# A change to a kernel

A Trainium2 kernel in Tile for eight cores. Each change is traced through the code before it is run; then its result is given, and at the end why.

## The inputs

From the reference program:

~~~python
kernel_name = 'mk_seq_postln_d1_jaxref_r8_92af12'
~~~

The reference program's inputs, by name, type and shape, before any split over the cores:

~~~text
L0_attn_x: bfloat16 [8, 1024, 128]
L0_attn_gamma: bfloat16 [128]
L0_attn_beta: bfloat16 [128]
L0_attn_f_in_w: bfloat16 [512, 128]
L0_attn_f_conv_w: bfloat16 [256, 1, 4]
L0_attn_f_conv_b: bfloat16 [256]
L0_attn_f_xproj_w: bfloat16 [40, 256]
L0_attn_f_dt_w: bfloat16 [256, 8]
L0_attn_f_dt_b: bfloat16 [256]
L0_attn_f_A_log: bfloat16 [256, 16]
L0_attn_f_D: bfloat16 [256]
L0_attn_f_out_w: bfloat16 [128, 256]
L0_attn_b_in_w: bfloat16 [512, 128]
L0_attn_b_conv_w: bfloat16 [256, 1, 4]
L0_attn_b_conv_b: bfloat16 [256]
L0_attn_b_xproj_w: bfloat16 [40, 256]
L0_attn_b_dt_w: bfloat16 [256, 8]
L0_attn_b_dt_b: bfloat16 [256]
L0_attn_b_A_log: bfloat16 [256, 16]
L0_attn_b_D: bfloat16 [256]
L0_attn_b_out_w: bfloat16 [128, 256]
L0_ffn_Wg: bfloat16 [128, 8]
L0_ffn_bg: bfloat16 [8]
L0_ffn_W0: bfloat16 [8, 128, 512]
L0_ffn_b0: bfloat16 [8, 512]
L0_ffn_W1: bfloat16 [8, 128, 512]
L0_ffn_b1: bfloat16 [8, 512]
L0_ffn_W2: bfloat16 [8, 512, 128]
L0_ffn_b2: bfloat16 [8, 128]
~~~

## The kernel

This version passes the check below. Parts that the changes do not touch are left out, as marked.

~~~python
import concourse.bass as bass
import concourse.tile as tile
from concourse import mybir
F32 = mybir.dt.float32
FR = mybir.dt.float32r
BF = mybir.dt.bfloat16
HF = mybir.dt.float16
ACT = mybir.ActivationFunctionType
ALU = mybir.AluOpType
AX = mybir.AxisListType
EPS = 1e-5
T = 1024
K = 512
def input_shard_spec():
    return {"L0_attn_x": (("core_a", "core_b", "hbm"), None, None)}
def kernel(tc, ins, outs):
    nc = tc.nc
    out = outs[0]
    x = ins["L0_attn_x"]
    dirs = ("f", "b")
    def P_(d, name):
        return ins["L0_attn_%s_%s" % (d, name)]
    with (
        tc.sbuf_pool(name="const", bufs=1) as cp,
        tc.tile_pool(name="dram", bufs=1, space=bass.MemoryType.DRAM) as dp,
    ):
        ps_ctx = tc.psum_pool(name="ps", bufs=1)
        pp = ps_ctx.__enter__()
        mm_ctx = tc.psum_pool(name="psm", bufs=1)
        cur = [mm_ctx.__enter__(), dict(tag="mm", bufs=2)]
        def mmt(shape, dtype, name):
            return cur[0].tile(shape, dtype, name=name, **cur[1])
        psq_ctx = tc.psum_pool(name="psq", bufs=1)
# ... lines 34 to 40 stand in the diff
                 "b": [("b0", ins["L0_ffn_b0"][:].rearrange("e (c p) -> (e c) p", p=128), 32),
                       ("b1", ins["L0_ffn_b1"][:].rearrange("e (c p) -> (e c) p", p=128), 32)]}
        for d in dirs:
            for nm in ("conv_b", "dt_b", "D"):
                vlist[d].append((d + nm, P_(d, nm)[:].rearrange("(h p) -> h p", h=2), 2))
            NV = sum(n for _, _, n in vlist[d])
            vec[d] = cp.tile([NV, 128], BF, name="vec" + d)
            r0 = 0
# ... lines 49 to 79 stand in the diff
        W2 = cp.tile([128, 8, 4, 128], BF, name="W2")
        ones = cp.tile([128, 128], BF, name="ones")
        nc.vector.memset(ones[:], 1.0)
        mhalf = cp.tile([128, 8], F32, name="mhalf")
        nc.vector.memset(mhalf[:], -0.5)
# ... lines 85 to 90 stand in the diff
        nc.vector.tensor_copy(out=ident32[:], in_=ident[:])
        xhi = cp.tile([128, T + 6], HF, name="xhi")
        xlo = cp.tile([128, T + 6], HF, name="xlo")
        for t in (xhi, xlo):
            nc.gpsimd.memset(t[:, 0:3], 0.0)
            nc.gpsimd.memset(t[:, T + 3:T + 6], 0.0)
        r = cp.tile([128, 8, 128], F32, name="r")
        vecT, aneg, dgD, outwT, chi, clo, zwT, xpT, dtT, hst = {}, {}, {}, {}, {}, {}, {}, {}, {}, {}
        c_dram = {(d, q): dp.tile([16, K], F32, name="cd%s%d" % (d, q)) for d in dirs for q in range(2)}
        u32, sz, dt, duT, BT = {}, {}, {}, {}, {}
        def col(nm, i=0):
            d, r0 = rows[nm]
# ... lines 103 to 190 stand in the diff
            pz = []
            for h in range(2):
                ps2 = mmt([128, 512], F32, "psz") if late else pq.tile([128, 512], F32, name="psz", tag="Q%d" % h)
                pz.append(ps2)
                for k, xt in enumerate((xhi, xlo)):
                    nc.tensor.matmul(ps2[:], lhsT=zwT[d][:, h, :], rhs=xt[:, 3 + q * K:3 + q * K + K], start=(k == 0), stop=(k == 1))
            yield
            for h in range(2):
                if late:
                    nc.scalar.copy(out=sz[(d, q)][:, h, :], in_=pz[h][:])
                else:
                    nc.scalar.activation(out=sz[(d, q)][:, h, :], in_=pz[h][:], func=ACT.Silu)
# ... lines 203 to 247 stand in the diff
                ps2 = mmt([128, K], F32, "psd")
                pd.append(ps2)
# ... lines 250 to 279 stand in the diff
                pass
        def norm(wp, src, dst, n, tag):
            st = wp.tile([128, n, 6], F32, name="st" + tag, bufs=1)
            mv = wp.tile([128, n, 2], F32, name="mv" + tag, bufs=1)
            for c in range(n):
                nc.vector.bn_stats(out=st[:, c, :], in_=src[:, c, :])
            for c in range(n):
                nc.vector.bn_aggr(out=mv[:, c, :], in_=st[:, c, :])
            rs = wp.tile([128, n], F32, name="rs" + tag, bufs=1)
            nc.vector.tensor_scalar_add(rs[:], mv[:, :, 1], EPS)
            nc.gpsimd.tensor_tensor(out=rs[:], in0=rs[:], in1=mhalf[:, 0:n], op=ALU.pow)
            yield
            for c in range(n):
                nc.vector.tensor_scalar(out=dst[:, c, :], in0=src[:, c, :], scalar1=mv[:, c, 0:1], scalar2=rs[:, c:c + 1],
                                        op0=ALU.subtract, op1=ALU.mult)
        Wg32 = cp.tile([128, 8], F32, name="Wg32")
        nc.vector.tensor_copy(out=Wg32[:], in_=Wg[:])
        xTs, wgts, accs = {}, {}, {}
        def gating(th, gp):
            def tg(t):
                return dict(bufs=1) if gp is cp else dict(tag=t, bufs=1 if t == "dg" else 2)
            c0 = th * 4
            x1 = gp.tile([128, 4, 128], F32, name="x1%d" % th, **tg("chi"))
            yield from norm(gp, r[:, c0:c0 + 4, :], x1, 4, "a%d" % th)
            yield
            tp = mmt([128, 4, 128], F32, "tp1")
            for c in range(4):
                nc.tensor.transpose(tp[:, c, :], x1[:, c, :], ident32[:])
            yield
            xT32 = gp.tile([128, 4, 128], F32, name="xT32%d" % th, **tg("clo"))
            nc.scalar.copy(out=xT32[:], in_=tp[:])
            xT = xTs[th] = gp.tile([128, 4, 128], HF, name="xT%d" % th, **tg("clo"))
            nc.scalar.copy(out=xT[:], in_=tp[:])
            yield
            lg = mmt([128, 4, 8], F32, "lg")
            for c in range(4):
                nc.tensor.matmul(lg[:, c, :], lhsT=xT32[:, c, :], rhs=Wg32[:], start=True, stop=True)
            yield
            ls = gp.tile([128, 4, 8], F32, name="ls%d" % th, bufs=1)
            nc.vector.tensor_tensor(out=ls[:], in0=lg[:], in1=bgB[:].unsqueeze(1).to_broadcast([128, 4, 8]), op=ALU.add)
            mx = gp.tile([128, 4, 8], F32, name="mx%d" % th, bufs=1)
            rep = gp.tile([128, 4, 8], F32, name="rep%d" % th, bufs=1)
            for c in range(4):
                nc.vector.max(out=mx[:, c, :], in_=ls[:, c, :])
            sm = gp.tile([128, 4, 1], F32, name="sm%d" % th, bufs=1)
            nc.vector.tensor_tensor(out=sm[:], in0=mx[:, :, 0:1], in1=mx[:, :, 1:2], op=ALU.add)
            nc.vector.memset(mx[:, :, 2:8], 3.0e38)
            e1 = gp.tile([128, 4, 8], F32, name="e1%d" % th, bufs=1)
            nc.vector.scalar_tensor_tensor(out=e1[:], in0=ls[:], scalar=2.0, in1=sm[:].to_broadcast([128, 4, 8]),
                                           op0=ALU.mult, op1=ALU.subtract)
            nc.scalar.activation(out=e1[:], in_=e1[:], func=ACT.Tanh, scale=0.5)
            for c in range(4):
                nc.vector.match_replace(out=rep[:, c, :], in_to_replace=mx[:, c, :], in_values=ls[:, c, :], imm_value=-3.0e38)
            nc.vector.tensor_tensor(out=rep[:], in0=rep[:], in1=ls[:], op=ALU.not_equal)
            yield
            nc.vector.scalar_tensor_tensor(out=e1[:], in0=e1[:], scalar=1.0, in1=rep[:], op0=ALU.add, op1=ALU.mult)
            wgt = wgts[th] = gp.tile([128, 4, 8], F32, name="wgt%d" % th, bufs=1)
            nc.vector.tensor_scalar_mul(wgt[:], e1[:], 0.5)
            wb = gp.tile([128, 4, 8], BF, name="wb%d" % th, bufs=1)
            nc.vector.tensor_copy(out=wb[:], in_=wgt[:])
            yield
            tw = mmt([8, 4, 128], BF, "tw")
# ... lines 342 to 348 stand in the diff
            for c in range(4):
                nc.tensor.matmul(pb[:, c, :], lhsT=wT[:, c, :], rhs=b2[:], start=True, stop=True)
            yield
# ... lines 352 to 382 stand in the diff
            yield 2
            yield from zproj("b", 0)
            yield from stage("b", 0)
            yield 3
            nc.sync.dma_start(out=W1[:], in_=ins["L0_ffn_W1"][:, :, :].rearrange("e p h -> p e h"))
            yield
            nc.sync.dma_start(out=W0[:], in_=ins["L0_ffn_W0"][:, :, :].rearrange("e p h -> p e h"))
            yield
            nc.sync.dma_start(out=W2[:], in_=ins["L0_ffn_W2"][:, :, :].rearrange("e (c p) k -> p e c k", p=128))
            yield
            while 2 not in done:
                yield
            yield from gating(1, cp)
            yield 4
        phases = [("f", 0, True), ("f", 1, False), ("b", 1, True), ("b", 0, False)]
        pairs = [(ph, np_) for ph in range(4) for np_ in range(8)]
        state = {}
        yps = {}
        mt = {}
        cnt = [0]
        def diag(i):
            ph, np_ = pairs[i]
# ... lines 405 to 411 stand in the diff
            else:
                for c in range(4):
                    for j in range(2):
                        nc.scalar.activation(out=Dg[:, c, :, j], in_=ident[:], func=ACT.Copy, scale=BT[key][:, c, n + j:n + j + 1])
            return Dg
        def qmm(i, h, Dg):
            key = phases[pairs[i][0]][0:2]
            Q = pq.tile([128, K, 2], F32, name="Q%d" % h, tag="Q%d" % h)
            for c in range(4):
                nc.tensor.matmul(Q[:, c * 128:(c + 1) * 128, :].rearrange("p t j -> p (t j)"), lhsT=duT[key][:, c, h * 128:(h + 1) * 128],
                                 rhs=Dg[:, c, :, :].rearrange("p t j -> p (t j)"), start=True, stop=True)
            return Q
        def ymm(i, j):
            ph, np_ = pairs[i]
            key = phases[ph][0:2]
            if np_ == 0 and j == 0:
                yps[ph] = [pp.tile([128, K], F32, name="y%d" % h, tag="y%d" % h) for h in range(2)]
                for h in range(2):
                    nc.tensor.matmul(yps[ph][h][:], lhsT=dgD[key[0]][:, h, :], rhs=u32[key][:, h, :], start=True, stop=False)
            for h in range(2):
                nc.tensor.matmul(yps[ph][h][:], lhsT=identr[:], rhs=mt[(i, j)][:, h, :], start=False, stop=(np_ == 7 and j == 1))
        ygs = {}
        done = set()
        pos = {}
        def finish_y(ph):
            key = phases[ph][0:2]
            yg = ygs[ph] = wp.tile([128, 2, K], F32, name="yg", bufs=1)
            for h in range(2):
                nc.vector.tensor_tensor(out=yg[:, h, :], in0=yps[ph][h][:], in1=sz[key][:, h, :], op=ALU.mult)
        def finish_o(ph):
            d, q = phases[ph][0:2]
            po = pos[ph] = mmt([128, 4, 128], F32, "po")
            ygv = ygs[ph][:].rearrange("k h (p c) -> k h c p", c=4)
            for c in range(4):
                for h in range(2):
                    nc.tensor.matmul(po[:, c, :], lhsT=ygv[:, h, c, :], rhs=outwT[d][:, h, :], start=(h == 0), stop=(h == 1))
        def finish_r(ph):
            d, q = phases[ph][0:2]
            done.add(ph)
            nc.vector.tensor_tensor(out=r[:, q * 4:q * 4 + 4, :], in0=pos[ph][:], in1=r[:, q * 4:q * 4 + 4, :], op=ALU.add)
        As = {}
        def exps(i, h):
            ph, np_ = pairs[i]
            d, q = key = phases[ph][0:2]
            for j in range(2):
                n = np_ * 2 + j
                a = As[(i, h, j)] = wp.tile([128, K], F32, name="a", bufs=8)
                nc.scalar.activation(out=a[:], in_=dt[key][:, h, :], func=ACT.Exp, scale=aneg[d][:, h, n:n + 1])
        Cbs = {}
        def cload(g):
            ph, np_ = pairs[g * 2]
            key = phases[ph][0:2]
            Cbs[g] = wp.tile([128, 4, K], F32, name="Cb", bufs=2)
            nc.sync.dma_start(out=Cbs[g][:], in_=c_dram[key][np_ * 2:np_ * 2 + 4, :].unsqueeze(0).to_broadcast([128, 4, K]))
        LAG = 2
        NP = len(pairs)
        gen = background()
        marks = [0]
        quota = 0.0
        def pump(n):
            for _ in range(n):
                v = next(gen, None)
                if v is not None:
                    marks[0] = v
        ms = tc.manual_schedule()
        ms.__enter__()
        cload(0)
        Dgs = {0: diag(0)}
        hq = []
        exps(0, 0)
        exps(0, 1)
        Dgs[1] = diag(1)
        def step(i):
            if i < NP and i % 2 == 0 and i // 2 + 1 < NP // 2:
                need = pairs[i + 2][0]
                while marks[0] < need:
                    pump(1)
                cload(i // 2 + 1)
            if i < NP:
                ph, np_ = pairs[i]
                d, q, first = phases[ph]
                Hs = [wp.tile([128, 2, K], F32, name="H", bufs=6) for j in range(2)]
            for h in range(2):
                if i < NP:
                    Q = qmm(i, h, Dgs[i])
                    for j in range(2):
                        n = np_ * 2 + j
                        a = As[(i, h, j)]
                        init = 0.0 if first else hst[d][:, n, h:h + 1]
                        H = Hs[j]
                        if d == "f":
                            nc.vector.tensor_tensor_scan(out=H[:, h, :], data0=a[:], data1=Q[:, :, j], initial=init, op0=ALU.mult, op1=ALU.add)
                        else:
                            nc.vector.tensor_tensor_scan(out=H[:, h, ::-1], data0=a[:, ::-1], data1=Q[:, ::-1, j], initial=init, op0=ALU.mult, op1=ALU.add)
# ... lines 506 to 509 left out
                if h == 0:
                    for hd, n, H in hq:
                        e = K - 1 if hd == "f" else 0
                        nc.scalar.copy(out=hst[hd][:, n, :], in_=H[:, :, e])
                    hq.clear()
                if h == 1:
                    if i + 2 < NP:
                        Dgs[i + 2] = diag(i + 2)
                    if i < NP:
                        for j in range(2):
                            n = np_ * 2 + j
                            H = Hs[j]
                            if first:
                                hq.append((d, n, H))
                            m = wp.tile([128, 2, K], FR, name="m", bufs=5)
                            eng = nc.vector if cnt[0] % 16 == 15 else nc.gpsimd
                            cnt[0] += 1
                            eng.tensor_tensor(out=m[:], in0=H[:], in1=Cbs[i // 2][:, n % 4, :].unsqueeze(1).to_broadcast([128, 2, K]), op=ALU.mult)
# ... lines 528 to 539 left out
        ms.__exit__(None, None, None)
        every, mine = {}, {}
        for th in range(2):
            every[th] = wp.tile([128, 8, 4, 128], BF, name="every%d" % th, tag="Cb")
            mine[th] = wp.tile([128, 4, 128], BF, name="mine%d" % th, tag="dtT", bufs=2)
        ov = out[:, :, :].rearrange("r (q p c) d -> q p r c d", p=128, c=4)
        psq_ctx.__exit__(None, None, None)
        mm_ctx.__exit__(None, None, None)
        psg_ctx = tc.psum_pool(name="psg", bufs=1)
        pg_ = psg_ctx.__enter__()
        cur[:] = [pg_, dict(tag="gt", bufs=1)]
        G = {}
        chunks = [(th, e, c) for th in (1, 0) for e in range(8) for c in range(4)]
        hgs, pys = {}, {}
        def updown(k):
            th, e, c = chunks[k]
            xr = xTs[th][:].rearrange("p c k -> p (c k)")
            G[k] = [pg_.tile([128, 512], F32, name=nm, bufs=nb) for nm, nb in (("pg", 2), ("ph", 3))]
            nc.tensor.matmul(G[k][0][:], lhsT=W1[:, e, c * 128:(c + 1) * 128], rhs=xr, start=True, stop=True)
            nc.tensor.matmul(G[k][1][:], lhsT=W0[:, e, c * 128:(c + 1) * 128], rhs=xr, start=True, stop=True)
        def glu(k):
            th, e, c = chunks[k]
            if c == 0:
                hgs[(th, e)] = wp.tile([128, 4, 512], HF, name="hg", tag="H", bufs=6)
            hg = hgs[(th, e)]
            sg = wp.tile([128, 512], HF, name="sg", tag="a", bufs=8)
            nc.scalar.activation(out=sg[:], in_=G[k][0][:], func=ACT.Silu, bias=col("b1", e * 4 + c))
            if c == 1 or (c == 0 and e % 3 == 0):
                hb = wp.tile([128, 512], HF, name="hb", tag="a", bufs=8)
                nc.scalar.activation(out=hb[:], in_=G[k][1][:], func=ACT.Identity, bias=col("b0", e * 4 + c))
                nc.gpsimd.tensor_tensor(out=hg[:, c, :], in0=hb[:], in1=sg[:], op=ALU.mult)
            else:
                nc.vector.scalar_tensor_tensor(out=hg[:, c, :], in0=G[k][1][:], scalar=col("b0", e * 4 + c), in1=sg[:],
                                               op0=ALU.add, op1=ALU.mult)
        def proj(k):
            if not 0 <= k - 4 < len(chunks):
                return
            th, e, t = chunks[k - 4]
            if t == 0:
                pys[(th, e)] = pp.tile([128, 4, 128], F32, name="py", tag="y%d" % (e % 2))
            for c in range(4):
                nc.tensor.matmul(pys[(th, e)][:, t, :], lhsT=hgs[(th, e)][:, c, t * 128:(t + 1) * 128], rhs=W2[:, e, c, :],
                                 start=(c == 0), stop=(c == 3))
        def combine(k):
            if k < 8 or k % 4 != 0 or k - 8 >= len(chunks):
                return
            th, e, _ = chunks[k - 8]
            ty = wp.tile([128, 4, 128], F32, name="ty", tag="a", bufs=8)
            nc.vector.tensor_tensor(out=ty[:], in0=pys[(th, e)][:], in1=wgts[th][:, :, e:e + 1].to_broadcast([128, 4, 128]), op=ALU.mult)
            (nc.vector if e == 7 else nc.gpsimd).tensor_tensor(out=accs[th][:], in0=accs[th][:], in1=ty[:], op=ALU.add)
        def finish(th):
            yield from norm(wp, accs[th][:], mine[th], 4, "b%d" % th)
            yield
            with tc.collective(replica_groups=[list(range(8))], shared_outs=[every[th][:]], sems=1) as cc:
                (recv,) = cc.sems
                cc.remote_dma_broadcast_einops(every[th][:], mine[th][:], remote_sem=recv, repeat="R p c k -> S p R c k")
                for _ in range(6 if th == 1 else 0):
                    yield
                cc.wait_inc(recv, 16, acquire=[every[th][:]])
            for rr in range(8):
                (nc.sync, nc.scalar)[rr % 2 if th == 0 else 0].dma_start(out=ov[th][:, rr, :, :], in_=every[th][:, rr, :, :])
        EN = mybir.EngineType
        ms = tc.manual_schedule(engines={EN.PE, EN.Activation, EN.DVE, EN.Pool})
        ms.__enter__()
# ... lines 604 to 608 left out
        for k in range(len(chunks) + 9):
# ... lines 610 to 617 left out
            if k == 4:
                step(NP + 3)
                side.append(gating(0, wp))
            if k == 42:
                side.append(finish(1))
            if k % 2 == 0 and side and next(side[0], 0) == 0:
                side.pop(0)
        ms.__exit__(None, None, None)
        run(finish(0))
        psg_ctx.__exit__(None, None, None)
        scan_ctx.__exit__(None, None, None)
        ps_ctx.__exit__(None, None, None)
~~~

## The check

Each version is built for the chip and then run in the instruction-level simulator with its race detector on. The run must end, and the outputs must be finite and agree with the reference within bounds. A version can fail by a data race, a semaphore race, a deadlock, NaN or inf, wrong values, a read of memory that it has not written, or a refusal by the build. The simulator fills memory that was never written with NaN and refuses most reads of bytes that still belong to an earlier tile. Tile gives a tile its slot at its first write; tiles of one tag take their slots in the order in which the code first writes them, while other ready work may be reordered; a deadlock over slots is found when the kernel is built.

## Change 1, to the kernel above

~~~diff
--- before.py
+++ after.py
@@ -34,7 +34,6 @@
         pq = psq_ctx.__enter__()
         X = [cp.tile([128, 4, 128], BF, name="X%d" % q) for q in range(2)]
         xv = x[0].rearrange("(q p c) d -> q p c d", p=128, c=4)
-        nc.sync.dma_start(out=X[0][:], in_=xv[0])
         inw, cw, xpw, dtw, alog, outw, vec, rows = {}, {}, {}, {}, {}, {}, {}, {}
         vlist = {"f": [("gamma", ins["L0_attn_gamma"][:].rearrange("(h p) -> h p", h=1), 1),
                        ("beta", ins["L0_attn_beta"][:].rearrange("(h p) -> h p", h=1), 1)],
@@ -49,31 +48,54 @@
             for nm, ap, n in vlist[d]:
                 rows[nm] = (d, r0)
                 r0 += n
-        qs_ = {"f": (nc.scalar, nc.sync), "b": (nc.sync, nc.sync)}
-        for d in dirs:
-            e0, e1 = qs_[d]
             inw[d] = cp.tile([128, 4, 128], BF, name="inw" + d)
-            e0.dma_start(out=inw[d][:], in_=P_(d, "in_w")[:, :].rearrange("(c p) k -> p c k", p=128))
             cw[d] = cp.tile([128, 2, 4], BF, name="cw" + d)
-            e1.dma_start(out=cw[d][:], in_=P_(d, "conv_w")[:, 0, :].rearrange("(h p) j -> p h j", p=128))
-            for i, (nm, ap, n) in enumerate(vlist[d]):
-                r0 = rows[nm][1]
-                (e0, e1)[i % 2].dma_start(out=vec[d][r0:r0 + n, :], in_=ap)
-            if d == "f":
-                nc.sync.dma_start(out=X[1][:], in_=xv[1])
             xpw[d] = cp.tile([40, 256], BF, name="xpw" + d)
-            e1.dma_start(out=xpw[d][:], in_=P_(d, "xproj_w")[:, :])
             dtw[d] = cp.tile([128, 2, 8], BF, name="dtw" + d)
-            e0.dma_start(out=dtw[d][:], in_=P_(d, "dt_w")[:, :].rearrange("(h p) r -> p h r", p=128))
             alog[d] = cp.tile([128, 2, 16], BF, name="alog" + d)
-            e1.dma_start(out=alog[d][:], in_=P_(d, "A_log")[:, :].rearrange("(h p) n -> p h n", p=128))
             outw[d] = cp.tile([128, 256], BF, name="outw" + d)
-            e1.dma_start(out=outw[d][:], in_=P_(d, "out_w")[:, :])
         Wg = cp.tile([128, 8], BF, name="Wg")
+        bgB = cp.tile([128, 8], BF, name="bgB")
+        b2 = cp.tile([8, 128], BF, name="b2")
+        def ld(eng, what, d=None):
+            if what == "X":
+                eng.dma_start(out=X[d][:], in_=xv[d])
+            elif what == "inw":
+                eng.dma_start(out=inw[d][:], in_=P_(d, "in_w")[:, :].rearrange("(c p) k -> p c k", p=128))
+            elif what == "cw":
+                eng.dma_start(out=cw[d][:], in_=P_(d, "conv_w")[:, 0, :].rearrange("(h p) j -> p h j", p=128))
+            elif what == "xpw":
+                eng.dma_start(out=xpw[d][:], in_=P_(d, "xproj_w")[:, :])
+            elif what == "dtw":
+                eng.dma_start(out=dtw[d][:], in_=P_(d, "dt_w")[:, :].rearrange("(h p) r -> p h r", p=128))
+            elif what == "alog":
+                eng.dma_start(out=alog[d][:], in_=P_(d, "A_log")[:, :].rearrange("(h p) n -> p h n", p=128))
+            elif what == "outw":
+                eng.dma_start(out=outw[d][:], in_=P_(d, "out_w")[:, :])
+            elif what == "vec":
+                for nm, ap, n in vlist[d]:
+                    r0 = rows[nm][1]
+                    eng.dma_start(out=vec[d][r0:r0 + n, :], in_=ap)
+        pro = tc.manual_schedule()
+        pro.__enter__()
+        ld(nc.sync, "X", 0)
+        ld(nc.scalar, "inw", "f")
+        ld(nc.sync, "cw", "f")
+        ld(nc.scalar, "xpw", "f")
+        ld(nc.sync, "vec", "f")
+        ld(nc.scalar, "dtw", "f")
+        ld(nc.scalar, "alog", "f")
+        ld(nc.sync, "X", 1)
+        ld(nc.sync, "inw", "b")
+        ld(nc.sync, "cw", "b")
+        ld(nc.sync, "alog", "b")
+        ld(nc.sync, "outw", "f")
+        ld(nc.sync, "vec", "b")
+        ld(nc.sync, "xpw", "b")
+        ld(nc.sync, "dtw", "b")
+        ld(nc.sync, "outw", "b")
         nc.sync.dma_start(out=Wg[:], in_=ins["L0_ffn_Wg"][:, :])
-        bgB = cp.tile([128, 8], BF, name="bgB")
         nc.sync.dma_start(out=bgB[:], in_=ins["L0_ffn_bg"][:].unsqueeze(0).to_broadcast([128, 8]))
-        b2 = cp.tile([8, 128], BF, name="b2")
         nc.sync.dma_start(out=b2[:], in_=ins["L0_ffn_b2"][:, :])
         W0 = cp.tile([128, 8, 512], BF, name="W0")
         W1 = cp.tile([128, 8, 512], BF, name="W1")
@@ -85,6 +107,11 @@
         ident = cp.tile([128, 128], BF, name="ident")
         nc.gpsimd.affine_select(out=ident[:], in_=ones[:], pattern=[[-1, 128]], compare_op=ALU.is_equal,
                                 fill=0.0, base=0, channel_multiplier=1)
+        warm = pq.tile([128, 512], F32, name="warm", tag="Q1")
+        def heat(n):
+            for _ in range(n):
+                nc.tensor.matmul(warm[:, 0:128], lhsT=ones[:], rhs=ones[:], start=True, stop=True)
+        heat(30)
         identr = cp.tile([128, 128], FR, name="identr")
         nc.vector.tensor_copy(out=identr[:], in_=ident[:])
         ident32 = cp.tile([128, 128], F32, name="ident32")
@@ -103,88 +130,89 @@
             return vecT[d][:, r0 + i:r0 + i + 1]
         scan_ctx = tc.sbuf_pool(name="scan", bufs=2)
         wp = scan_ctx.__enter__()
-        wc = [0]
-        def wmt(shape, dtype, name):
-            wc[0] += 1
-            return pp.tile(shape, dtype, name=name, tag="y%d" % (wc[0] % 2))
-        def weights(d):
-            vps = wmt([128, vec[d].shape[0]], BF, "vps")
+        psw, wts = {}, {}
+        def w_vec(d):
             n = vec[d].shape[0]
+            vps = pp.tile([128, n], BF, name="vps", tag="y0") if d == "f" else mmt([128, n], BF, "vps")
             nc.tensor.transpose(vps[:], vec[d][:], ident[0:n, 0:n])
             vecT[d] = cp.tile([128, n], F32, name="vecT" + d)
             nc.vector.tensor_copy(out=vecT[d][:], in_=vps[:])
-            yield
+        def w_alloc(d):
             chi[d] = wp.tile([128, 2, 4, 128], HF, name="chi", bufs=2)
             clo[d] = wp.tile([128, 2, 4, 128], BF, name="clo", bufs=2)
             zwT[d] = wp.tile([128, 2, 128], BF, name="zwT", bufs=2)
-            for h in range(2):
-                dg = wp.tile([128, 4, 128], BF, name="dg", bufs=1)
-                nc.vector.tensor_tensor(out=dg[:], in0=ident[:].unsqueeze(1).to_broadcast([128, 4, 128]),
-                                        in1=cw[d][:, h, :].unsqueeze(2).to_broadcast([128, 4, 128]), op=ALU.mult)
-                ps = wmt([128, 512], F32, "psw")
-                nc.tensor.matmul(ps[:], lhsT=inw[d][:, h, :], rhs=dg[:].rearrange("p a b -> p (a b)"), start=True, stop=True)
-                nc.scalar.copy(out=chi[d][:, h, :, :].rearrange("p a b -> p (a b)"), in_=ps[:])
-                nc.vector.tensor_tensor(out=clo[d][:, h, :, :].rearrange("p a b -> p (a b)"), in0=ps[:],
-                                        in1=chi[d][:, h, :, :].rearrange("p a b -> p (a b)"), op=ALU.subtract)
-                yield
-            tz = wmt([128, 2, 128], BF, "tz")
-            for h in range(2):
-                nc.tensor.transpose(tz[:, h, :], inw[d][:, 2 + h, :], ident[:])
-            nc.scalar.copy(out=zwT[d][:], in_=tz[:])
             xpT[d] = wp.tile([128, 2, 96], F32, name="xpT", bufs=2)
+            dtT[d] = wp.tile([8, 2, 128], FR, name="dtT", bufs=2)
+            aneg[d] = cp.tile([128, 2, 16], F32, name="aneg" + d)
+            dgD[d] = cp.tile([128, 2, 128], F32, name="dgD" + d)
+            outwT[d] = cp.tile([128, 2, 128], F32, name="owT" + d)
+            hst[d] = cp.tile([128, 16, 2], F32, name="hst" + d)
             nc.gpsimd.memset(xpT[d][:], 0.0)
-            tx = wmt([128, 2, 40], BF, "tx")
-            for h in range(2):
-                nc.tensor.transpose(tx[:, h, :], xpw[d][:, h * 128:(h + 1) * 128], ident[0:40, 0:40])
+        dgs = {}
+        def w_dg(d, h):
+            dg = dgs[(d, h)] = wp.tile([128, 4, 128], BF, name="dg", tag="a", bufs=8)
+            nc.vector.tensor_tensor(out=dg[:], in0=ident[:].unsqueeze(1).to_broadcast([128, 4, 128]),
+                                    in1=cw[d][:, h, :].unsqueeze(2).to_broadcast([128, 4, 128]), op=ALU.mult)
+        def w_psw(d, h):
+            ps = psw[(d, h)] = pp.tile([128, 512], F32, name="psw", tag="y%d" % h)
+            nc.tensor.matmul(ps[:], lhsT=inw[d][:, h, :], rhs=dgs[(d, h)][:].rearrange("p a b -> p (a b)"), start=True, stop=True)
+        def w_chi(d, h):
+            nc.scalar.copy(out=chi[d][:, h, :, :].rearrange("p a b -> p (a b)"), in_=psw[(d, h)][:])
+        def w_clo(d, h):
+            nc.vector.tensor_tensor(out=clo[d][:, h, :, :].rearrange("p a b -> p (a b)"), in0=psw[(d, h)][:],
+                                    in1=chi[d][:, h, :, :].rearrange("p a b -> p (a b)"), op=ALU.subtract)
+        def w_tr(d, wt):
+            wts[d] = wt
+            for h in range(2):
+                nc.tensor.transpose(wt[:, h * 128:(h + 1) * 128], inw[d][:, 2 + h, :], ident[:])
+            for h in range(2):
+                nc.tensor.transpose(wt[:, 256 + h * 128:384 + h * 128], outw[d][:, h * 128:(h + 1) * 128], ident[:])
+            for h in range(2):
+                nc.tensor.transpose(wt[:, 512 + h * 40:552 + h * 40], xpw[d][:, h * 128:(h + 1) * 128], ident[0:40, 0:40])
+            for h in range(2):
+                nc.tensor.transpose(wt[0:8, 640 + h * 128:768 + h * 128], dtw[d][:, h, :], ident[:])
+        def w_ev(d):
+            wt = wts[d]
+            tx = wt[:, 512:592].rearrange("p (h a) -> p h a", h=2)
             nc.scalar.copy(out=xpT[d][:, :, 0:8], in_=tx[:, :, 0:8])
             nc.scalar.copy(out=xpT[d][:, :, 32:96].rearrange("p h (a b) -> p h a b", a=2)[:, :, :, 0:16],
                            in_=tx[:, :, 8:40].rearrange("p h (a b) -> p h a b", a=2))
-            yield
-            dtT[d] = wp.tile([8, 2, 128], FR, name="dtT", bufs=2)
-            td = wmt([8, 2, 128], BF, "td")
-            for h in range(2):
-                nc.tensor.transpose(td[:, h, :], dtw[d][:, h, :], ident[:])
-            nc.vector.tensor_copy(out=dtT[d][:], in_=td[:])
-            aneg[d] = cp.tile([128, 2, 16], F32, name="aneg" + d)
-            nc.scalar.activation(out=aneg[d][:], in_=alog[d][:], func=ACT.Exp)
+            nc.scalar.copy(out=dtT[d][:].rearrange("p h k -> p (h k)"), in_=wt[0:8, 640:896])
+            nc.scalar.copy(out=zwT[d][:].rearrange("p h k -> p (h k)"), in_=wt[:, 0:256])
+            nc.scalar.copy(out=outwT[d][:].rearrange("p h k -> p (h k)"), in_=wt[:, 256:512])
+        def w_misc(d):
             nc.vector.tensor_scalar_mul(aneg[d][:], aneg[d][:], -1.0)
-            dgD[d] = cp.tile([128, 2, 128], F32, name="dgD" + d)
             for h in range(2):
                 nc.vector.tensor_scalar_mul(dgD[d][:, h, :], ident32[:], col(d + "D", h))
-            outwT[d] = cp.tile([128, 2, 128], F32, name="owT" + d)
-            to = wmt([128, 2, 128], BF, "to")
-            for h in range(2):
-                nc.tensor.transpose(to[:, h, :], outw[d][:, h * 128:(h + 1) * 128], ident[:])
-            nc.scalar.copy(out=outwT[d][:], in_=to[:])
-            hst[d] = cp.tile([128, 16, 2], F32, name="hst" + d)
-            yield
-        def ln(q):
-            st = wp.tile([128, 4, 6], F32, name="st")
-            mv = wp.tile([128, 4, 2], F32, name="mv")
+        lns, mv_, xh_, tp_ = {}, {}, {}, {}
+        def ln_stat(q):
+            st = wp.tile([128, 4, 6], F32, name="st", bufs=2)
+            mv = mv_[q] = wp.tile([128, 4, 2], F32, name="mv", bufs=2)
             for c in range(4):
                 nc.vector.bn_stats(out=st[:, c, :], in_=X[q][:, c, :])
+            for c in range(4):
                 nc.vector.bn_aggr(out=mv[:, c, :], in_=st[:, c, :])
-            rstd = wp.tile([128, 4], F32, name="rstd")
+            rstd = lns[q] = wp.tile([128, 4], F32, name="rstd", bufs=2)
             nc.vector.tensor_scalar_add(rstd[:], mv[:, :, 1], EPS)
             nc.gpsimd.tensor_tensor(out=rstd[:], in0=rstd[:], in1=mhalf[:, 0:4], op=ALU.pow)
-            yield
-            xh = wp.tile([128, 4, 128], F32, name="xh", bufs=1)
-            for c in range(4):
-                nc.vector.tensor_scalar(out=xh[:, c, :], in0=X[q][:, c, :], scalar1=mv[:, c, 0:1], scalar2=rstd[:, c:c + 1],
+        def ln_xh(q):
+            xh = xh_[q] = wp.tile([128, 4, 128], F32, name="xh", bufs=1)
+            for c in range(4):
+                nc.vector.tensor_scalar(out=xh[:, c, :], in0=X[q][:, c, :], scalar1=mv_[q][:, c, 0:1], scalar2=lns[q][:, c:c + 1],
                                         op0=ALU.subtract, op1=ALU.mult)
-            tp = mmt([128, 4, 128], F32, "tp")
-            for c in range(4):
-                nc.tensor.transpose(tp[:, c, :], xh[:, c, :], ident32[:])
-            yield
+        def ln_tp(q, tp):
+            tp_[q] = tp
+            for c in range(4):
+                nc.tensor.transpose(tp[:, c, :], xh_[q][:, c, :], ident32[:])
+        def ln_ev(q):
             sl = slice(3 + q * K, 3 + q * K + K)
             x32 = wp.tile([128, K], F32, name="x32", bufs=1)
-            nc.scalar.activation(out=xhi[:, sl].rearrange("k (p c) -> k c p", c=4), in_=tp[:], func=ACT.Identity,
+            nc.scalar.activation(out=xhi[:, sl].rearrange("k (p c) -> k c p", c=4), in_=tp_[q][:], func=ACT.Identity,
                                  scale=col("gamma"), bias=col("beta"))
-            nc.vector.tensor_scalar(out=x32[:].rearrange("k (p c) -> k c p", c=4), in0=tp[:],
+            nc.vector.tensor_scalar(out=x32[:].rearrange("k (p c) -> k c p", c=4), in0=tp_[q][:],
                                     scalar1=col("gamma"), scalar2=col("beta"), op0=ALU.mult, op1=ALU.add)
             nc.vector.tensor_sub(out=xlo[:, sl], in0=x32[:], in1=xhi[:, sl])
             nc.gpsimd.tensor_scalar_mul(r[:, q * 4:q * 4 + 4, :], X[q][:], 2.0)
-            yield
         pend = []
         def zproj(d, q, late=True):
             sz[(d, q)] = wp.tile([128, 2, K], F32, name="sz", bufs=3)
@@ -203,45 +231,66 @@
             if late:
                 pend.append(sz[(d, q)])
             yield
-        def stage(d, q, bg=True):
+        def s_alloc(d, q):
             key = (d, q)
             u32[key] = wp.tile([128, 2, K], F32, name="u32", bufs=2)
             dt[key] = wp.tile([128, 2, K], F32, name="dt", bufs=2)
             duT[key] = wp.tile([128, 4, 256], FR, name="duT", bufs=2)
             BT[key] = wp.tile([128, 4, 16], F32, name="BT", bufs=3)
+        def s_conv(d, q, h, ps, part):
+            k = 0
+            for wt, xt in ((chi, xhi), (clo, xhi), (chi, xlo)):
+                for j in range(4):
+                    o = 3 + q * K + (j - 3 if d == "f" else 3 - j)
+                    if k in part:
+                        nc.tensor.matmul(ps[:], lhsT=wt[d][:, h, j, :], rhs=xt[:, o:o + K], start=(k == 0), stop=(k == 11))
+                    k += 1
+        def s_u(d, q, h, ps):
+            nc.scalar.activation(out=u32[(d, q)][:, h, :], in_=ps[:], func=ACT.Silu, bias=col(d + "conv_b", h))
+        def s_psx(d, q, ps):
+            for h in range(2):
+                nc.tensor.matmul(ps[:], lhsT=xpT[d][:, h, :], rhs=u32[(d, q)][:, h, :], start=(h == 0), stop=(h == 1))
+        def s_xev(d, q, ps, e):
+            xr = wp.tile([8, K], FR, name="xr", tag="xh", bufs=1)
+            bc = wp.tile([96, K], F32, name="bc", tag="x32", bufs=1)
+            for o, i in ((xr[:], ps[0:8, :]), (bc[:], ps[:])):
+                if e == "act":
+                    nc.scalar.copy(out=o, in_=i)
+                else:
+                    nc.vector.tensor_copy(out=o, in_=i)
+            nc.sync.dma_start(out=c_dram[(d, q)][:], in_=bc[64:80, :])
+            return xr, bc
+        def s_dt(d, q, h, ps):
+            nc.scalar.activation(out=dt[(d, q)][:, h, :], in_=ps[:], func=ACT.Softplus, bias=col(d + "dt_b", h))
+        def s_pb(d, q, pb, bc):
+            for c in range(4):
+                nc.tensor.transpose(pb[:, c, :], bc[32:48, c * 128:(c + 1) * 128], ident32[32:48, 32:48])
+        def s_du(d, q, h, du):
+            nc.vector.tensor_mul(out=du[:, h, :], in0=dt[(d, q)][:, h, :], in1=u32[(d, q)][:, h, :])
+        def s_pt(h, du, pt):
+            for c in range(4):
+                nc.tensor.matmul(pt[:, c, :], lhsT=du[:, h, c * 128:(c + 1) * 128], rhs=identr[:], start=True, stop=True)
+        def stage(d, q):
+            key = (d, q)
+            s_alloc(d, q)
             pu = []
             for h in range(2):
                 ps = mmt([128, 512], F32, "psu")
                 pu.append(ps)
-                k = 0
-                for j in range(4):
-                    o = 3 + q * K + (j - 3 if d == "f" else 3 - j)
-                    for wt, xt in ((chi, xhi), (chi, xlo), (clo, xhi)):
-                        nc.tensor.matmul(ps[:], lhsT=wt[d][:, h, j, :], rhs=xt[:, o:o + K], start=(k == 0), stop=(k == 11))
-                        k += 1
-                        if k == 6:
-                            yield
+                s_conv(d, q, h, ps, range(0, 6))
                 yield
-            for h in range(2):
-                nc.scalar.activation(out=u32[key][:, h, :], in_=pu[h][:], func=ACT.Silu, bias=col(d + "conv_b", h))
+                s_conv(d, q, h, ps, range(6, 12))
+                yield
+            for h in range(2):
+                s_u(d, q, h, pu[h])
             while pend:
                 t = pend.pop()
                 nc.scalar.activation(out=t[:], in_=t[:], func=ACT.Silu)
-            if not bg:
-                yield from zproj(d, q, False)
             yield
             ps = mmt([96, K], F32, "psx")
-            for h in range(2):
-                nc.tensor.matmul(ps[:], lhsT=xpT[d][:, h, :], rhs=u32[key][:, h, :], start=(h == 0), stop=(h == 1))
-            yield
-            xr = wp.tile([8, K], FR, name="xr", tag="xh", bufs=1)
-            nc.scalar.copy(out=xr[:], in_=ps[0:8, :])
-            bc = wp.tile([96, K], F32, name="bc", tag="x32", bufs=1)
-            if bg:
-                nc.scalar.copy(out=bc[:], in_=ps[:])
-            else:
-                nc.vector.tensor_copy(out=bc[:], in_=ps[:])
-            nc.sync.dma_start(out=c_dram[key][:], in_=bc[64:80, :])
+            s_psx(d, q, ps)
+            yield
+            xr, bc = s_xev(d, q, ps, "act")
             yield
             pd = []
             for h in range(2):
@@ -250,30 +299,23 @@
                 nc.tensor.matmul(ps2[:], lhsT=dtT[d][:, h, :], rhs=xr[:], start=True, stop=True)
             yield
             for h in range(2):
-                nc.scalar.activation(out=dt[key][:, h, :], in_=pd[h][:], func=ACT.Softplus, bias=col(d + "dt_b", h))
+                s_dt(d, q, h, pd[h])
             yield
             pb = mmt([128, 4, 16], F32, "pb")
-            for c in range(4):
-                nc.tensor.transpose(pb[:, c, :], bc[32:48, c * 128:(c + 1) * 128], ident32[32:48, 32:48])
+            s_pb(d, q, pb, bc)
             du = wp.tile([128, 2, K], FR, name="du", bufs=1)
             for h in range(2):
-                nc.vector.tensor_mul(out=du[:, h, :], in0=dt[key][:, h, :], in1=u32[key][:, h, :])
+                s_du(d, q, h, du)
             nc.vector.tensor_copy(out=BT[key][:], in_=pb[:])
             yield
             pts = []
-            for c2 in range(2):
-                pt = mmt([128, 2, 256], F32, "pt")
+            for h in range(2):
+                pt = mmt([128, 4, 128], F32, "pt")
                 pts.append(pt)
-                for c in range(2):
-                    for h in range(2):
-                        t0 = (c2 * 2 + c) * 128
-                        nc.tensor.matmul(pt[:, c, h * 128:(h + 1) * 128], lhsT=du[:, h, t0:t0 + 128], rhs=identr[:], start=True, stop=True)
-            yield
-            for c2 in range(2):
-                if bg or c2 == 0:
-                    nc.scalar.copy(out=duT[key][:, c2 * 2:c2 * 2 + 2, :], in_=pts[c2][:])
-                else:
-                    nc.vector.tensor_copy(out=duT[key][:, c2 * 2:c2 * 2 + 2, :], in_=pts[c2][:])
+                s_pt(h, du, pt)
+            yield
+            for h in range(2):
+                nc.scalar.copy(out=duT[key][:, :, h * 128:(h + 1) * 128], in_=pts[h][:])
             yield
         def run(g):
             for _ in g:
@@ -342,7 +384,7 @@
             for c in range(4):
                 nc.tensor.transpose(tw[:, c, :], wb[:, c, :], ident[:])
             yield
-            wT = gp.tile([8, 4, 128], BF, name="wT%d" % th, **tg("dg"))
+            wT = gp.tile([8, 4, 128], BF, name="wT%d" % th, **tg("dtT"))
             nc.scalar.copy(out=wT[:], in_=tw[:])
             yield
             pb = mmt([128, 4, 128], F32, "pb")
@@ -352,31 +394,89 @@
             acc = accs[th] = gp.tile([128, 4, 128], F32, name="acc%d" % th, **tg("chi"))
             nc.vector.tensor_tensor(out=acc[:], in0=pb[:], in1=x1[:], op=ALU.add)
             yield
-        l0, l1 = ln(0), ln(1)
-        next(l0)
-        w = weights("f")
-        next(w)
-        next(w)
-        next(l0)
-        next(w)
-        next(l0)
-        st0 = stage("f", 0, False)
-        next(st0)
-        next(st0)
-        run(w)
-        next(l1)
-        next(l1)
-        for _ in range(2):
-            next(st0)
-        run(l1)
-        wb_ = weights("b")
-        next(wb_)
-        next(wb_)
-        run(st0)
-        run(wb_)
+        scr = wp.tile([128, 1], F32, name="scr", bufs=1)
+        ln_stat(0)
+        w_alloc("f")
+        w_alloc("b")
+        w_dg("f", 0)
+        w_dg("f", 1)
+        w_psw("f", 0)
+        w_psw("f", 1)
+        w_chi("f", 0)
+        w_chi("f", 1)
+        w_vec("f")
+        ln_xh(0)
+        heat(4)
+        ln_tp(0, mmt([128, 4, 128], F32, "tp"))
+        w_clo("f", 0)
+        w_clo("f", 1)
+        ln_ev(0)
+        w_tr("f", pq.tile([128, 896], BF, name="wt", tag="Q0"))
+        w_ev("f")
+        heat(4)
+        for d in dirs:
+            nc.scalar.activation(out=aneg[d][:], in_=alog[d][:], func=ACT.Exp)
+        key = ("f", 0)
+        s_alloc("f", 0)
+        pu = [mmt([128, 512], F32, "psu"), mmt([128, 512], F32, "psu")]
+        s_conv("f", 0, 0, pu[0], range(12))
+        ln_stat(1)
+        w_dg("b", 0)
+        w_dg("b", 1)
+        ln_xh(1)
+        w_psw("b", 0)
+        w_psw("b", 1)
+        tq = pq.tile([128, 2, 4, 128], F32, name="tq", tag="Q1")
+        ln_tp(1, tq[:, 0, :, :])
+        s_u("f", 0, 0, pu[0])
+        w_chi("b", 0)
+        w_chi("b", 1)
+        s_conv("f", 0, 1, pu[1], range(12))
+        s_u("f", 0, 1, pu[1])
+        ln_ev(1)
+        w_clo("b", 0)
+        w_clo("b", 1)
+        w_misc("f")
+        psx = mmt([96, K], F32, "psx")
+        s_psx("f", 0, psx)
+        nc.scalar.activation(out=scr[:], in_=ident32[:, 0:1], func=ACT.Softplus)
+        xr, bc = s_xev("f", 0, psx, "dve")
+        sz[key] = wp.tile([128, 2, K], F32, name="sz", bufs=3)
+        pz = pq.tile([128, 2, K], F32, name="pz", tag="Q0")
+        pd = pq.tile([128, 2, K], F32, name="pd", tag="Q1")
+        for k, xt in enumerate((xhi, xlo)):
+            nc.tensor.matmul(pz[:, 0, :], lhsT=zwT["f"][:, 0, :], rhs=xt[:, 3:3 + K], start=(k == 0), stop=(k == 1))
+        for h in range(2):
+            nc.tensor.matmul(pd[:, h, :], lhsT=dtT["f"][:, h, :], rhs=xr[:], start=True, stop=True)
+            s_dt("f", 0, h, pd[:, h, :])
+        pb = mmt([128, 4, 16], F32, "pb")
+        s_pb("f", 0, pb, bc)
+        for k, xt in enumerate((xhi, xlo)):
+            nc.tensor.matmul(pz[:, 1, :], lhsT=zwT["f"][:, 1, :], rhs=xt[:, 3:3 + K], start=(k == 0), stop=(k == 1))
+        nc.vector.tensor_copy(out=BT[key][:], in_=pb[:])
+        nc.vector.tensor_copy(out=sz[key][:, 0, :], in_=pz[:, 0, :])
+        pend.append(sz[key])
+        nc.scalar.activation(out=scr[:], in_=ident32[:, 0:1], func=ACT.Exp)
+        du = wp.tile([128, 2, K], FR, name="du", bufs=1)
+        pts = []
+        for h in range(2):
+            s_du("f", 0, h, du)
+            pt = mmt([128, 4, 128], F32, "pt")
+            pts.append(pt)
+            s_pt(h, du, pt)
+        for h in range(2):
+            nc.vector.tensor_copy(out=duT[key][:, :, h * 128:(h + 1) * 128], in_=pts[h][:])
+        nc.vector.tensor_copy(out=sz[key][:, 1, :], in_=pz[:, 1, :])
+        pro.__exit__(None, None, None)
         def background():
             yield from stage("f", 1)
             yield 1
+            w_vec("b")
+            w_tr("b", mmt([128, 896], BF, "wt"))
+            yield
+            w_ev("b")
+            w_misc("b")
+            yield
             yield from zproj("f", 1)
             yield from zproj("b", 1)
             yield from stage("b", 1)
@@ -405,7 +505,7 @@
             key = phases[ph][0:2]
             n = np_ * 2
             Dg = wp.tile([128, 4, 128, 2], FR, name="Dg", bufs=3)
-            if np_ in ((1, 2, 4, 5, 6, 7) if ph < 3 else (1, 4, 6)):
+            if i < 2 or np_ in ((1, 2, 4, 5, 6, 7) if ph < 3 else (1, 4, 6)):
                 for j in range(2):
                     nc.gpsimd.affine_select(out=Dg[:, :, :, j], in_=BT[key][:, :, n + j:n + j + 1].to_broadcast([128, 4, 128]),
                                             pattern=[[0, 4], [-1, 128]], compare_op=ALU.is_equal, fill=0.0, base=0, channel_multiplier=1)
~~~

### Trace

1. Hunks in order.
   - The X[0] load moves into a helper `ld`. All prologue loads are reissued inside `pro = tc.manual_schedule()`.
   - `warm` is added: one PSUM tile in `pq`, tag Q1, written by `heat`.
   - `weights` is split into `w_vec`, `w_alloc`, `w_dg`, `w_psw`, `w_chi`, `w_clo`, `w_tr`, `w_ev`, `w_misc`. These use tags y0, y1, Q0 and mm, and SBUF tag "a" for dg.
   - `ln` is split into `ln_stat`, `ln_xh`, `ln_tp`, `ln_ev`.
   - `stage` is split into `s_*`; pt becomes one tile per h.
   - wT in gating takes tag dtT instead of dg.
   - The prologue is a straight list, closed by `pro.__exit__`. `background` now prepares direction b.
   - `diag` uses Pool for i < 2.

2. Loads. Does every tile that is read get a load? X 0 and 1, inw, cw, xpw, vec, dtw, alog and outw for f and b, then Wg, bgB, b2: each appears once. `vec` still walks `vlist[d]` with `rows[nm][1]`, so all NV rows are written. Nothing is missing.

3. `warm`. `heat(30)` reads `ones`, written by `nc.vector.memset(ones[:], 1.0)` earlier. The tile is [128,512] F32, one bank, with 128 columns written and none read. The next Q1 tile is `tq`, first written by `ln_tp(1, ...)`, after the last `heat(4)`. All writers of `warm` are earlier on PE, so this slot passes on.

4. PSUM banks: y0 and y1 take 2, mm takes 2, Q0 and Q1 take 2 each (Q is [128,512,2] F32, 4 KiB). The total is 8. `wt` [128,896] BF is 1792 bytes, one bank; `pz`, `pd`, `tq` are two banks each. The sizes fit.

5. `wt` columns. Transposes write 0:256 (z), 256:512 (outw), 512:592 (xpw, 40 each) and rows 0:8 of 640:896 (dtw). `w_ev` reads 0:256, 256:512, 512:592 and `wt[0:8, 640:896]`. Columns 592:640 are never read. The Trainium skill's PSUM page says 2-byte transposes write pairs as 4-byte words. Every run here is even in length and starts on an even column, so each element lands at its own place.

6. mm slots by first write: tp slot 0, psu0 slot 1, psu1 slot 0, psx slot 1, pb slot 0, pt0 slot 1, pt1 slot 0. psu1 needs tp released by `ln_ev(0)`, which stands before `s_conv("f", 0, 1, ...)` and needs nothing from psu1. psx needs `s_u(0)`; pb needs `s_u(1)`; pt0 needs `s_xev`; pt1 needs the BT copy. Each releasing reader stands earlier in the list than the new writer.

7. The same question for y0 and y1, whose pool is `tc.psum_pool(name="ps", bufs=1)`, so one slot each. Written uses in order:
   - `w_psw("f", 0)`: `pp.tile([128, 512], F32, name="psw", tag="y%d" % h)`, y0.
   - `w_psw("f", 1)`: y1.
   - `w_chi("f", 0)`, `w_chi("f", 1)`: ACT reads both.
   - `w_vec("f")`: `vps = pp.tile([128, n], BF, name="vps", tag="y0") if d == "f"`, y0 again.
   - `ln_xh(0)`, `heat(4)`, `ln_tp(0, ...)`.
   - `w_clo("f", 0)`: DVE reads `in0=psw[(d, h)][:]`, still the first y0 tile.
   Does vps ask for y0 while the earlier tile has a reader to come? It does: `w_clo("f", 0)` stands after `w_vec("f")`.

8. Following that to the engines. The first write of vps is `nc.tensor.transpose(vps[:], vec[d][:], ident[0:n, 0:n])` on PE. It needs y0 free, so it needs all accessors of psw (f,0), including the subtract of `w_clo("f", 0)` on DVE. DVE in written order holds `nc.vector.tensor_copy(out=vecT[d][:], in_=vps[:])`, then the four `tensor_scalar` of `ln_xh(0)`, then the subtract. The copy needs the vps transpose, which waits for the subtract, which is queued behind the copy. The PSUM page gives VectorE as strict FIFO, so DVE cannot step past the copy.

9. Could scheduling break the cycle? If Tile were free to reorder, the subtract depends only on psw and chi and could go ahead of the copy. This region, however, lies between `pro.__enter__()` and `pro.__exit__(None, None, None)` of `tc.manual_schedule()` with no engine list, and is evidently meant to keep the written order on every engine. The old prologue stood outside such a block, so reordering was available there. With written order kept, nothing else frees y0: the tag has one slot and vps is a separate tile, not a view of psw.

10. Does the y1 chain have the same shape? psw (f,1) on y1 is followed on y1 by psw (b,1), after `w_clo("f", 1)`, so y1 is sound. psw (b,0) on y0 follows vps and its copy, and is sound too. Only vps is misplaced.

11. The remaining places.
    - dg on tag "a" is 1024 bytes against 2048 for `a`; four are taken of eight slots.
    - wT on dtT is [8,4,128] BF, 1024 bytes a partition, equal to dtT [8,2,128] FR.
    - `pend.append(sz[key])` comes before the second half of sz is copied, but the Silu is written in `stage("f", 1)`, after that copy.
    - `aneg["b"]` is negated by `w_misc("b")`, before mark 2 and so before any b phase.
    - `tq`, `pz` and `pd` are written and read bank by bank under Tile's own dependencies.
    - `s_xev` with "dve" copies PSUM to SBUF on VectorE, which may read PSUM.
    No second fault appears.

12. Weighing. The finding is one cycle over slot y0: vps transpose, vecT copy, `w_clo("f", 0)`, release of psw, vps transpose. It holds on every run if manual scheduling keeps the written order, and it sits near the start of the kernel. The build's slot allocation should meet it before any value is computed. The main doubt is whether the manual block truly fixes DVE order. The forecast is a deadlock over the y0 slot, found when the kernel is built.

Verdict before the run: it deadlocks (chance of passing: 7 in 100).

### Result

The version deadlocked.

~~~text
concourse.bass_interp.DeadlockException: Deadlock detected!
Tile vps_260 (needed by I-261, InstMatmult from kernel.py::137) is waiting for a slot of tag 'y0' of pool 'ps' (bufs=1); all of that tag's slots are held by psw_254.
If the tiles on a line above must be live at the same time, raise bufs= for their tag or give some of them another tag.
Core 0, ins I-263, InstTensorCopy from kernel.py::139 deadlocked waiting for instruction I-261, InstMatmult from kernel.py::137 to complete in instruction I-263
Core 0, ins I-265, InstTensorScalarPtr from kernel.py::201 deadlocked waiting for instruction I-263, InstTensorCopy from kernel.py::139 to start in instruction I-265
Core 0, ins I-266, InstTensorScalarPtr from kernel.py::201 deadlocked waiting for instruction I-265, InstTensorScalarPtr from kernel.py::201 to start in instruction I-266
Core 0, ins I-267, InstTensorScalarPtr from kernel.py::201 deadlocked waiting for instruction I-266, InstTensorScalarPtr from kernel.py::201 to start in instruction I-267
Core 0, ins I-269, InstMatmult from kernel.py::113 deadlocked waiting for instruction I-261, InstMatmult from kernel.py::137 to start in instruction I-269
Core 0, ins I-270, InstMatmult from kernel.py::113 deadlocked waiting for instruction I-269, InstMatmult from kernel.py::113 to start in instruction I-270
Core 0, ins I-271, InstMatmult from kernel.py::113 deadlocked waiting for instruction I-270, InstMatmult from kernel.py::113 to start in instruction I-271
Core 0, ins I-274, InstMatmult from kernel.py::206 deadlocked waiting for instruction I-26
~~~

## Trying a fix

Steps 7 to 9 found this: vps_260 is the second y0 tile, psw_254 the first. I-261 is the vps transpose, I-263 the vecT copy on VectorE, ahead of `w_clo("f", 0)`. With `vps` second on the one-slot tag y0, `w_vec("f")` must follow that reader and precede `ln_ev(0)`. The message is cut.

~~~diff
--- before.py
+++ after.py
@@ -405,5 +405,4 @@
         w_chi("f", 0)
         w_chi("f", 1)
-        w_vec("f")
         ln_xh(0)
         heat(4)
@@ -411,4 +410,5 @@
         w_clo("f", 0)
         w_clo("f", 1)
+        w_vec("f")
         ln_ev(0)
         w_tr("f", pq.tile([128, 896], BF, name="wt", tag="Q0"))
~~~

Both `w_clo` reads now stand before the first write of vps, so y0 is released by earlier work, and `vecT` is still written before `ln_ev(0)` reads gamma and beta. The mm, Q0 and Q1 orders and all space totals stay as they were. The remaining risk is a hidden fault in the background, which gains two yields while its pumping rests on left-out lines. Chance of passing: 85 in 100.

The patched version passed the check.

The run confirms that moving `w_vec("f")` behind the `w_clo("f", …)` calls removes the deadlock and that no second fault shows in this check; the patched version was not run on a chip. It cures the fault and adds no wait beyond the written order. In the written order the `vps` transpose and `vecT` copy no longer precede `ln_xh(0)`. The forecast's doubt about pumping, which rested on left-out lines, did not come true.

## Why change 1 failed

A one-slot tag passes on only when the old tile's last use, read or write, is done, so under a fixed order nothing that needs the new tile may stand ahead of that use on its engine, nor ahead of anything that the use waits for on another engine. The order is fixed here by `tc.manual_schedule()` around the prologue: the "to start" waits hold each listed `tensor_scalar` behind the VectorE instruction before it, though none reads `vecT`. Before the change the prologue had no manual block, transposed `vps` ahead of both `psw` tiles of direction f and wrote each subtract right after its copy.

On a chip. The build stops while the instructions are being ordered, so no program exists and nothing reaches a chip.

The trace in hindsight. Steps 7 and 8 hold and decided it. Step 9 rested partly on a guess, that the manual block keeps the written order; the message's "to start" waits settle it. The patched version passed with the rest of the change in place, which also supports step 10's clearing of `y1` and step 11's "No second fault appears".

To carry over. When a change puts instructions under `tc.manual_schedule()`, list for each tag whose slots are reused the last uses of the tile that must give up its slot. Then check that neither those uses nor anything they wait for, on any engine, stands in that engine's written order behind something that depends on the new tile.
